# A change to a kernel

A Trainium2 kernel in Tile for eight cores. Each change is traced through the code before it is run; then its result is given, and at the end why.

## The inputs

From the reference program:

~~~python
kernel_name = 'mk_conv_attn_hybrid_d2_conv_nchw256_r2_8e67aa'
~~~

The reference program's inputs, by name, type and shape, before any split over the cores:

~~~text
x: bfloat16 [2, 128, 32, 32]
L0_conv_gn_weight: bfloat16 [128]
L0_conv_gn_bias: bfloat16 [128]
L0_conv_qkv_weight: bfloat16 [384, 128]
L0_conv_out_weight: bfloat16 [128, 128]
L0_conv_out_bias: bfloat16 [128]
L1_attn_Wk: bfloat16 [128, 128]
L1_attn_bk: bfloat16 [128]
L1_attn_Wq: bfloat16 [128, 128]
L1_attn_bq: bfloat16 [128]
L1_attn_Wv: bfloat16 [128, 128]
L1_attn_bv: bfloat16 [128]
L1_attn_Wr: bfloat16 [128, 128]
L1_attn_br: bfloat16 [128]
L1_ffn_Wr: bfloat16 [128, 8]
L1_ffn_br: bfloat16 [8]
L1_ffn_ln_g: bfloat16 [8, 128]
L1_ffn_ln_b: bfloat16 [8, 128]
L1_ffn_W1: bfloat16 [8, 128, 512]
L1_ffn_b1: bfloat16 [8, 512]
L1_ffn_W2: bfloat16 [8, 512, 128]
L1_ffn_b2: bfloat16 [8, 128]
~~~

## The kernel

This version passes the check below. Parts that the changes do not touch are left out, as marked.

~~~python
import math
import ml_dtypes
import numpy as np
import concourse.bass as bass
from concourse import mybir
AF = mybir.ActivationFunctionType
ALU = mybir.AluOpType
AX = mybir.AxisListType
BF = mybir.dt.bfloat16
F32 = mybir.dt.float32
I32 = mybir.dt.int32
RG = [list(range(8))]
EPS = 1e-5
# ... lines 14 to 16 left out
def kernel(tc, ins, outs):
    nc = tc.nc
    out = outs[0]
    PE, ACT, DVE, POOL, SP = (mybir.EngineType.PE, mybir.EngineType.Activation, mybir.EngineType.DVE,
# ... lines 21 to 25 left out
    cb = np.concatenate([eye, np.ones((128, 128), np.float32), one0, hmask], axis=1)
# ... lines 27 to 29 left out
    cfm = np.concatenate([gmask, hm4, np.full((128, 2), -0.5, np.float32), np.full((128, 1), EPS, np.float32),
                          np.full((128, 9), math.e, np.float32)], axis=1)
# ... lines 32 to 36 left out
    with (
        tc.sbuf_pool(name="const", bufs=1) as cp,
        tc.sbuf_pool(name="work", bufs=2) as wp,
        tc.psum_pool(name="psT", bufs=4) as psT,
        tc.psum_pool(name="psM", bufs=4) as psM,
    ):
        def mm_tile(shape, dt=F32):
            return psM.tile(shape, dt, name="mm", tag="mm")
        def bank(shape):
            return psT.tile(shape, F32, name="t", tag="t")
        def nosync(a, b):
            tc.add_manual_dep(a.ins, b.ins.name,
                              mybir.DependencyInfo(mybir.DependencyClass.NoSync, mybir.DependencyReason.DATA),
                              reason="engine order")
        x_sb = [cp.tile([128, 1024], BF, name=f"x{b}") for b in range(2)]
        xv = ins["x"][:].rearrange("b c h w -> b c (h w)")
        nc.sync.dma_start(out=x_sb[0][:], in_=xv[0])
        cbf = cp.tile([128, 512], BF, name="cbf_sb")
        nc.scalar.dma_start(out=cbf[:, 0:128], in_=cbf_d[:, 0:128])
        qkvw = cp.tile([128, 3, 128], BF, name="qkvw")
        nc.scalar.dma_start(out=qkvw[:], in_=ins["L0_conv_qkv_weight"][:].rearrange("(t p) c -> p t c", p=128))
        nc.scalar.preload_act_table_set("natural_log_exp_and_others")
        ident, onesb, one0b = cbf[:, 0:128], cbf[:, 128:256], cbf[:, 256:384]
        hmask3 = cbf[:, 384:512].rearrange("p (h v) -> p h v", h=8)
        rows = cp.tile([32, 128], BF, name="rows")
        nc.gpsimd.memset(rows[:], 0.0)
        row0 = cp.tile([128, 2, 128], BF, name="row0")
        nc.gpsimd.memset(row0[:], 0.0)
        cf = cp.tile([128, 144], F32, name="cf_sb")
        nc.sync.dma_start(out=cf[:], in_=cf_d[:])
        gmaskf, hm4f, mhalf, epst, etile = cf[:, 0:128], cf[:, 128:132], cf[:, 132:134], cf[:, 134:135], cf[:, 135:143]
        for i, n in enumerate(["L0_conv_gn_weight", "L0_conv_gn_bias"]):
            nc.sync.dma_start(out=rows[i : i + 1, :], in_=ins[n][:].unsqueeze(0))
        nc.sync.dma_start(out=x_sb[1][:], in_=xv[1])
        nc.sync.dma_start(out=cbf[:, 128:512], in_=cbf_d[:, 128:512])
        pid = nc.gpsimd.partition_id()
        rows2 = cp.tile([32, 128], BF, name="rows2")
        nc.gpsimd.memset(rows2[:], 0.0)
        wsm = cp.tile([128, 5, 128], BF, name="wsm")
        for i, n in enumerate(["L0_conv_out_weight", "L1_attn_Wk", "L1_attn_Wq", "L1_attn_Wv", "L1_attn_Wr"]):
            nc.sync.dma_start(out=wsm[:, i, :], in_=ins[n][:])
        nc.sync.dma_start(out=rows2[8:16, :], in_=ins["L1_ffn_ln_g"][:])
        nc.sync.dma_start(out=rows2[16:24, :], in_=ins["L1_ffn_ln_b"][:])
        w1_sb = cp.tile([128, 8, 512], BF, name="w1_sb")
        w2_sb = cp.tile([128, 8, 512], BF, name="w2_sb")
        for hf in range(2):
            nc.sync.dma_start(out=w1_sb[:, 4 * hf : 4 * hf + 4, :],
                              in_=ins["L1_ffn_W1"][4 * hf : 4 * hf + 4].rearrange("e d h -> d e h"))
        for hf in range(2):
            nc.sync.dma_start(out=w2_sb[:, 4 * hf : 4 * hf + 4, :].rearrange("p e (hc d) -> p e hc d", hc=4),
                              in_=ins["L1_ffn_W2"][4 * hf : 4 * hf + 4].rearrange("e (p hc) d -> p e hc d", hc=4))
        xo = cp.tile([128, 2, 128], BF, name="xo")
        def own(b):
            nc.gpsimd.tensor_copy(
                out=xo[:, b, :].unsqueeze(2),
                in_=x_sb[b][:].rearrange("p (d j) -> p d j", j=8)[:, :, bass.ds(pid, 1)])
        own(0)
        nc.gpsimd.dma_start(out=row0[0:1, 0, :], in_=ins["L0_conv_out_bias"][:].unsqueeze(0))
        own(1)
        nc.gpsimd.dma_start(out=row0[0:1, 1, :], in_=ins["L1_attn_bq"][:].unsqueeze(0))
        for i, n in enumerate(["L1_attn_br", "L1_attn_bv"]):
            nc.gpsimd.dma_start(out=rows2[i : i + 1, :], in_=ins[n][:].unsqueeze(0))
        esl = cp.tile([128, 2, 128], BF, name="esl")
        nc.gpsimd.dma_start(out=esl[:].rearrange("p e t -> p (e t)"), in_=esel_d[:])
        b1_sb = cp.tile([128, 512], BF, name="b1_sb")
        for g in range(4):
            nc.gpsimd.dma_start(out=b1_sb[32 * g : 32 * g + 8, :], in_=ins["L1_ffn_b1"][:])
        wr_sb = cp.tile([128, 8], BF, name="wr_sb")
        nc.gpsimd.dma_start(out=wr_sb[:], in_=ins["L1_ffn_Wr"][:])
        fbr = cp.tile([128, 8], BF, name="fbr")
        nc.gpsimd.dma_start(out=fbr[:], in_=ins["L1_ffn_br"][:].unsqueeze(0).broadcast_to([128, 8]))
        b2_sb = cp.tile([8, 128], BF, name="b2_sb")
        nc.gpsimd.dma_start(out=b2_sb[:], in_=ins["L1_ffn_b2"][:])
        ez = [cp.tile([128, 4, 2, 48], BF, name=f"ez{b}") for b in range(2)]
        va = [cp.tile([128, 8, 17], BF, name=f"va{b}") for b in range(2)]
        for b in range(2):
            nc.gpsimd.memset(ez[b][:], 0.0)
            nc.gpsimd.memset(va[b][:, :, 16:17], 1.0)
        identf = cp.tile([128, 128], F32, name="identf")
        nc.gpsimd.tensor_copy(out=identf[:], in_=ident)
# ... lines 117 to 183 stand in the diff
                    kt = 4 * i + t
# ... lines 185 to 207 stand in the diff
                                 start=(kt == 0 and h == 0), stop=(kt == 7 and h == 3))
        def normalise(po, on):
# ... lines 210 to 241 stand in the diff
            nc.vector.memset(mpad[:], 0.0)
# ... lines 243 to 249 stand in the diff
            nc.vector.tensor_tensor(out=mpad[:, :, 0:1], in0=mh[:, :, 0:1], in1=mh[:, :, 1:2], op=ALU.min)
            pm = mm_tile([128, 128], BF)
            nc.tensor.transpose(pm[:], mpad[:].rearrange("p h i -> p (h i)"), ident)
            mT = wp.tile([128, 128], BF, name="mT", bufs=1)
            nc.vector.tensor_copy(out=mT[:], in_=pm[:])
# ... lines 255 to 261 stand in the diff
                    for j in range(4):
                        kt = 4 * i + j
                        nc.tensor.matmul(t[:, j, :], lhsT=k[32 * h : 32 * h + 32, 128 * kt : 128 * kt + 128],
                                         rhs=q[32 * h : 32 * h + 32, :], start=False, stop=(j == 3))
                    nc.scalar.activation(out=pt_sb[:, 4 * i : 4 * i + 4, h, :], in_=t[:], func=AF.Exp)
            po = mm_tile([128, 4, 33])
            for h in range(4):
                pv_mm(po, pt_sb, v, h, range(8))
            normalise(po, on)
        def rstd(b, dst, var, act):
            if act:
                nc.scalar.activation(out=dst, in_=var, func=AF.Ln, bias=epst)
                nc.scalar.activation(out=dst, in_=dst, func=AF.Exp, scale=-0.5)
# ... lines 275 to 309 stand in the diff
            nc.vector.tensor_scalar(out=dg[:], in0=ident, scalar1=nm[:, 0:1], scalar2=None, op0=ALU.mult)
            nc.tensor.matmul(pkq[:, 0, :], lhsT=onesb, rhs=dg[:], start=False, stop=True)
# ... lines 312 to 317 stand in the diff
            pc = mm_tile([128, 17])
            for s in range(2):
                for qd in range(4):
# ... lines 321 to 327 stand in the diff
                (recv,) = cc.sems
# ... lines 329 to 360 stand in the diff
            nc.vector.tensor_reduce(out=cs[:].unsqueeze(2), in_=cw[:].rearrange("p s v -> p v s"), axis=AX.X, op=ALU.add)
            rz = wp.tile([128, 1], F32, name="rz")
            nc.vector.reciprocal(rz[:], cs[:, 16:17])
# ... lines 364 to 373 stand in the diff
            nc.vector.tensor_add(out=t2[:], in0=po2[:], in1=t1[:])
            st = wp.tile([128, 6], F32, name="st2")
            nc.vector.bn_stats(st[:], t2[:])
            mv = wp.tile([128, 2], F32, name="mv2")
            nc.vector.bn_aggr(mv[:], st[:])
            ve = wp.tile([128, 2], F32, name="ve2")
            nc.vector.tensor_scalar(out=ve[:, 0:1], in0=mv[:, 1:2], scalar1=1.0 + EPS, scalar2=EPS * EPS, op0=ALU.mult, op1=ALU.add)
            nc.vector.tensor_scalar(out=ve[:, 1:2], in0=mv[:, 1:2], scalar1=1.0, scalar2=EPS, op0=ALU.mult, op1=ALU.add)
# ... lines 382 to 406 stand in the diff
            nc.vector.tensor_add(out=L[:], in0=pl[:], in1=fbr[:])
            top = wp.tile([128, 8], F32, name="top")
            nc.vector.max(top[:], L[:])
            nb = wp.tile([128, 1], F32, name="nb")
            nc.vector.tensor_scalar(out=nb[:], in0=top[:, 0:1], scalar1=top[:, 1:2], scalar2=-0.5, op0=ALU.add, op1=ALU.mult)
# ... lines 412 to 470 stand in the diff
            with tc.collective(replica_groups=RG, shared_outs=[allx[:]], sems=1) as cc:
# ... lines 472 to 533 stand in the diff
~~~

## The check

Each version is built for the chip and then run in the instruction-level simulator with its race detector on. The run must end, and the outputs must be finite and agree with the reference within bounds. A version can fail by a data race, a semaphore race, a deadlock, NaN or inf, wrong values, a read of memory that it has not written, or a refusal by the build. The simulator fills memory that was never written with NaN and refuses most reads of bytes that still belong to an earlier tile. Tile gives a tile its slot at its first write; tiles of one tag take their slots in the order in which the code first writes them, while other ready work may be reordered; a deadlock over slots is found when the kernel is built. The race detector takes semaphore waits and drains, with what follows from them, as order. Queue order serves between TensorE's matmuls and transposes, except in the row-tile case below; on another engine it does not order a compute instruction's write after an earlier compute instruction's read, whatever the distance. It also counts as data races, when nothing orders them, two engines on one PSUM bank and 32-partition quadrant, reads included; two matmuls from different row tiles of one tiling mode into one bank and quadrant; and two Pool instructions in which different Q7 cores both read or both write the same 16 partitions, the cores being counted from each operand's start partition. A wait on an engine's compute instruction covers its earlier compute instructions. Most reads of SBUF or PSUM bytes last written under another tensor's name are refused, padding included.

## Change 1, to the kernel above

~~~diff
--- before.py
+++ after.py
@@ -117,67 +117,79 @@
         wrf = cp.tile([128, 8], F32, name="wrf")
         nc.gpsimd.tensor_copy(out=wrf[:], in_=wr_sb[:])
         wqkvT = cp.tile([128, 3, 128], BF, name="wqkvT")
-        pt = mm_tile([128, 3, 128], BF)
-        for t in range(3):
-            nc.tensor.transpose(pt[:, t, :], qkvw[:, t, :], ident)
-        nc.scalar.activation(
-            out=wqkvT[:].rearrange("c t (n i) -> c n t i", n=4),
-            in_=pt[:].rearrange("c t p -> c (t p)").rearrange("c (n t i) -> c n t i", n=4, t=3),
-            func=AF.Copy)
         cols = cp.tile([128, 32], F32, name="cols")
-        pt = mm_tile([128, 32], BF)
-        nc.tensor.transpose(pt[:], rows[:], ident[0:32, 0:32])
-        nc.vector.tensor_copy(out=cols[:], in_=pt[:])
         gbb = cp.tile([128, 1], BF, name="gbb")
-        nc.vector.tensor_copy(out=gbb[:], in_=cols[:, 1:2])
-        pt = mm_tile([128, 2])
-        nc.tensor.matmul(pt[:, 0:1], lhsT=wqkvT[:, 0, :], rhs=gbb[:], start=True, stop=True)
-        nc.tensor.matmul(pt[:, 1:2], lhsT=wqkvT[:, 2, :], rhs=gbb[:], start=True, stop=True)
         beta = cp.tile([128, 2], F32, name="beta")
-        nc.vector.tensor_copy(out=beta[:], in_=pt[:])
+        def s_w1():
+            pt = mm_tile([128, 3, 128], BF)
+            for t in range(3):
+                nc.tensor.transpose(pt[:, t, :], qkvw[:, t, :], ident)
+            nc.scalar.activation(
+                out=wqkvT[:].rearrange("c t (n i) -> c n t i", n=4),
+                in_=pt[:].rearrange("c t p -> c (t p)").rearrange("c (n t i) -> c n t i", n=4, t=3),
+                func=AF.Copy)
+            yield
+            pt = mm_tile([128, 32], BF)
+            nc.tensor.transpose(pt[:], rows[:], ident[0:32, 0:32])
+            nc.vector.tensor_copy(out=cols[:], in_=pt[:])
+            nc.vector.tensor_copy(out=gbb[:], in_=cols[:, 1:2])
+            yield
+            pt = mm_tile([128, 2])
+            nc.tensor.matmul(pt[:, 0:1], lhsT=wqkvT[:, 0, :], rhs=gbb[:], start=True, stop=True)
+            nc.tensor.matmul(pt[:, 1:2], lhsT=wqkvT[:, 2, :], rhs=gbb[:], start=True, stop=True)
+            nc.vector.tensor_copy(out=beta[:], in_=pt[:])
+            yield
         INV = 1.0 / math.sqrt(128.0)
-        K, V, Q, FLAG = [None] * 2, [None] * 2, [None] * 2, [None] * 2
-        def gn(b):
+        K, V, Q, XN, FLAG, ON, T1, PKQ, ALLP, QT, R2 = ([None, None] for _ in range(11))
+        PT = [cp.tile([128, 8, 4, 128], BF, name=f"pT{b}") for b in range(2)]
+        def s_gn(b):
             st = wp.tile([128, 2, 6], F32, name="gst")
-            for i in range(2):
-                nc.vector.bn_stats(st[:, i, :], x_sb[b][:, 512 * i : 512 * i + 512])
             mv = wp.tile([128, 2], F32, name="gmv")
+            nc.vector.bn_stats(st[:, 0, :], x_sb[b][:, 0:512])
+            if b == 1:
+                yield
+            nc.vector.bn_stats(st[:, 1, :], x_sb[b][:, 512:1024])
             nc.vector.bn_aggr(mv[:], st[:])
             nc.vector.scalar_tensor_tensor(out=mv[:, 1:2], in0=mv[:, 0:1], scalar=mv[:, 0:1], in1=mv[:, 1:2],
                                            op0=ALU.mult, op1=ALU.add)
+            yield
             pg = mm_tile([128, 2])
             nc.tensor.matmul(pg[:], lhsT=gmaskf, rhs=mv[:], start=True, stop=True)
+            yield
             gs = wp.tile([128, 4], F32, name="gs")
             nc.vector.tensor_copy(out=gs[:, 0:2], in_=pg[:])
             nc.vector.scalar_tensor_tensor(out=gs[:, 2:3], in0=gs[:, 0:1], scalar=gs[:, 0:1], in1=gs[:, 1:2],
                                            op0=ALU.mult, op1=ALU.subtract)
-            nc.scalar.activation(out=gs[:, 3:4], in_=gs[:, 2:3], func=AF.Ln, scale=-1.0, bias=epst)
-            nc.scalar.activation(out=gs[:, 3:4], in_=gs[:, 3:4], func=AF.Exp, scale=-0.5)
+            if b == 0:
+                nc.scalar.activation(out=gs[:, 3:4], in_=gs[:, 2:3], func=AF.Ln, scale=-1.0, bias=epst)
+                nc.scalar.activation(out=gs[:, 3:4], in_=gs[:, 3:4], func=AF.Exp, scale=-0.5)
+            else:
+                nc.gpsimd.tensor_scalar(out=gs[:, 3:4], in0=gs[:, 2:3], scalar1=-1.0, scalar2=EPS, op0=ALU.mult, op1=ALU.add)
+                nc.gpsimd.tensor_tensor(out=gs[:, 3:4], in0=gs[:, 3:4], in1=mhalf[:, 0:1], op=ALU.pow)
+            yield
             nc.vector.tensor_mul(out=gs[:, 3:4], in0=gs[:, 3:4], in1=cols[:, 0:1])
             xno = wp.tile([128, 128], BF, name="xno")
             xn = wp.tile([128, 1024], BF, name="xn")
-            for o, i in ((xn[:, 0:512], x_sb[b][:, 0:512]), (xno[:], xo[:, b, :]), (xn[:, 512:1024], x_sb[b][:, 512:1024])):
-                nc.vector.tensor_scalar(out=o, in0=i, scalar1=gs[:, 0:1], scalar2=gs[:, 3:4], op0=ALU.subtract, op1=ALU.mult)
-            return xn, xno
-        def qkv(b, xn, xno):
             q = wp.tile([128, 128], BF, name="q")
             k = wp.tile([128, 1024], BF, name="k")
             v = wp.tile([128, 8, 4, 33], BF, name="v")
             nc.gpsimd.memset(v[:, :, :, 32:33], 1.0)
-            for i in range(2):
-                pk = mm_tile([128, 512])
-                nc.tensor.matmul(pk[:], lhsT=wqkvT[:, 1, :], rhs=xn[:, 512 * i : 512 * i + 512], start=True, stop=True)
-                if b == 0 and i == 0:
-                    nc.scalar.activation(out=k[:, 512 * i : 512 * i + 512], in_=pk[:], func=AF.Copy)
-                else:
-                    nc.vector.tensor_copy(out=k[:, 512 * i : 512 * i + 512], in_=pk[:])
-                if i == 0:
-                    pq = mm_tile([128, 128])
-                    nc.tensor.matmul(pq[:], lhsT=wqkvT[:, 0, :], rhs=xno[:], start=True, stop=True)
-                    nc.vector.tensor_scalar(out=q[:], in0=pq[:], scalar1=beta[:, 0:1], scalar2=INV, op0=ALU.add, op1=ALU.mult)
-            K[b], V[b], Q[b] = k, v, q
-        def vproj(b, xn):
-            v = V[b]
+            K[b], V[b], Q[b], XN[b] = k, v, q, xn
+            ps = []
+            for o, i, w in ((xn[:, 0:512], x_sb[b][:, 0:512], 1), (xno[:], xo[:, b, :], 0), (xn[:, 512:1024], x_sb[b][:, 512:1024], 1)):
+                nc.vector.tensor_scalar(out=o, in0=i, scalar1=gs[:, 0:1], scalar2=gs[:, 3:4], op0=ALU.subtract, op1=ALU.mult)
+                p = mm_tile([128, 512 if w else 128])
+                nc.tensor.matmul(p[:], lhsT=wqkvT[:, w, :], rhs=o, start=True, stop=True)
+                ps.append(p)
+            nc.scalar.activation(out=k[:, 0:512], in_=ps[0][:], func=AF.Copy)
+            nc.vector.tensor_scalar(out=q[:], in0=ps[1][:], scalar1=beta[:, 0:1], scalar2=INV, op0=ALU.add, op1=ALU.mult)
+            if b == 0:
+                nc.scalar.activation(out=k[:, 512:1024], in_=ps[2][:], func=AF.Copy)
+            else:
+                nc.vector.tensor_copy(out=k[:, 512:1024], in_=ps[2][:])
+            yield
+        def s_v(b):
+            xn, v = XN[b], V[b]
             for i in range(2):
                 pv = mm_tile([128, 4, 128])
                 for t in range(4):
@@ -185,23 +197,44 @@
                     nc.tensor.matmul(pv[:, t, :], lhsT=xn[:, 128 * kt : 128 * kt + 128], rhs=wqkvT[:, 2, :],
                                      start=True, stop=True)
                 o, a = v[:, 4 * i : 4 * i + 4, :, 0:32], pv[:].rearrange("p t (h d) -> p t h d", h=4)
-                if i == 0:
+                if b == 0 and i == 0:
                     nc.scalar.activation(out=o, in_=a, func=AF.Copy)
                 else:
                     nc.vector.tensor_copy(out=o, in_=a)
-        def flag(b):
-            mq = wp.tile([128, 2], F32, name="mq")
+                yield
+        def s_flag(b):
+            mq = wp.tile([128, 3], F32, name="mq")
+            nc.vector.tensor_reduce(out=mq[:, 1:2], in_=K[b][:, 0:512], axis=AX.X, op=ALU.max, apply_absolute_value=True)
+            yield
+            nc.vector.tensor_reduce(out=mq[:, 2:3], in_=K[b][:, 512:1024], axis=AX.X, op=ALU.max, apply_absolute_value=True)
             nc.vector.tensor_reduce(out=mq[:, 0:1], in_=Q[b][:], axis=AX.X, op=ALU.max, apply_absolute_value=True)
-            nc.vector.tensor_reduce(out=mq[:, 1:2], in_=K[b][:], axis=AX.X, op=ALU.max, apply_absolute_value=True)
+            nc.vector.tensor_tensor(out=mq[:, 1:2], in0=mq[:, 1:2], in1=mq[:, 2:3], op=ALU.max)
             mp = wp.tile([128, 1], F32, name="mp")
             nc.vector.tensor_mul(out=mp[:], in0=mq[:, 0:1], in1=mq[:, 1:2])
+            yield
             pf = mm_tile([1, 4])
             nc.tensor.matmul(pf[:], lhsT=mp[:], rhs=hm4f, start=True, stop=True)
+            yield
             mx = wp.tile([1, 1], F32, name="mx")
             nc.vector.tensor_reduce(out=mx[:], in_=pf[:], axis=AX.X, op=ALU.max)
             fl = cp.tile([1, 1], I32, name=f"fl{b}")
             nc.vector.tensor_scalar(out=fl[:], in0=mx[:], scalar1=SAFE, scalar2=None, op0=ALU.is_gt)
-            FLAG[b] = nc.values_load(fl[:], engines=(PE, ACT, DVE))
+            FLAG[b] = fl
+            yield
+        def s_t(b):
+            k, q = K[b], Q[b]
+            for i in range(2):
+                for pr in range(2):
+                    ts = [bank([128, 4, 128]) for _ in range(2)]
+                    for j in range(4):
+                        kt = 4 * i + j
+                        for hh in range(2):
+                            h = 2 * pr + hh
+                            nc.tensor.matmul(ts[hh][:, j, :], lhsT=k[32 * h : 32 * h + 32, 128 * kt : 128 * kt + 128],
+                                             rhs=q[32 * h : 32 * h + 32, :], start=True, stop=True)
+                    for hh in range(2):
+                        nc.scalar.activation(out=PT[b][:, 4 * i : 4 * i + 4, 2 * pr + hh, :], in_=ts[hh][:], func=AF.Exp)
+                    yield
         def pv_mm(po, pt_sb, v, h, kts):
             for kt in kts:
                 nc.tensor.matmul(po[:, h, :], lhsT=pt_sb[:, kt, h, :], rhs=v[:, kt, h, :],
@@ -210,32 +243,20 @@
             rc = wp.tile([128, 4], F32, name="rc")
             nc.vector.reciprocal(rc[:].unsqueeze(2), po[:, :, 32:33])
             nc.vector.tensor_tensor(out=on[:], in0=po[:, :, 0:32], in1=rc[:].unsqueeze(2).broadcast_to([128, 4, 32]), op=ALU.mult)
-        def attn(b):
-            k, v, q = K[b], V[b], Q[b]
-            pt_sb = wp.tile([128, 8, 4, 128], BF, name="pT")
-            steps = [(pr, i) for i in range(2) for pr in range(2)]
-            for n, (pr, i) in enumerate(steps):
-                ts = [bank([128, 4, 128]) for _ in range(2)]
-                for j in range(4):
-                    kt = 4 * i + j
-                    for hh in range(2):
-                        h = 2 * pr + hh
-                        nc.tensor.matmul(ts[hh][:, j, :], lhsT=k[32 * h : 32 * h + 32, 128 * kt : 128 * kt + 128],
-                                         rhs=q[32 * h : 32 * h + 32, :], start=True, stop=True)
-                for hh in range(2):
-                    nc.scalar.activation(out=pt_sb[:, 4 * i : 4 * i + 4, 2 * pr + hh, :], in_=ts[hh][:], func=AF.Exp)
-            return pt_sb
-        def attn_pv(b, pt_sb):
-            v = V[b]
+        def s_pv(b):
             po = mm_tile([128, 4, 33])
-            for pr, i in [(pr, i) for i in range(2) for pr in range(2)]:
-                for hh in range(2):
-                    pv_mm(po, pt_sb, v, 2 * pr + hh, range(4 * i, 4 * i + 4))
+            for i in range(2):
+                for h in range(4):
+                    pv_mm(po, PT[b], V[b], h, range(4 * i, 4 * i + 4))
+                yield
             on = wp.tile([128, 4, 32], BF, name="on")
             normalise(po, on)
-            with tc.If(FLAG[b] > 0):
+            ON[b] = on
+            yield
+            fl = nc.values_load(FLAG[b][:], engines=(PE, ACT, DVE))
+            with tc.If(fl > 0):
                 attn_safe(b, on)
-            return on
+            yield
         def attn_safe(b, on):
             k, v, q = K[b], V[b], Q[b]
             mpad = wp.tile([128, 4, 32], BF, name="mpad", bufs=1)
@@ -243,7 +264,7 @@
             mh = wp.tile([128, 4, 2], F32, name="mh", bufs=1)
             for h in range(4):
                 for i in range(2):
-                    s = bank([128, 512])
+                    s = mm_tile([128, 512])
                     nc.tensor.matmul(s[:], lhsT=q[32 * h : 32 * h + 32, :], rhs=k[32 * h : 32 * h + 32, 512 * i : 512 * i + 512],
                                      start=True, stop=True)
                     nc.vector.tensor_reduce(out=mh[:, h, i : i + 1], in_=s[:], axis=AX.X, op=ALU.max, negate=True)
@@ -255,7 +276,7 @@
             pt_sb = wp.tile([128, 8, 4, 128], BF, name="pT2", bufs=1)
             for h in range(4):
                 for i in range(2):
-                    t = bank([128, 4, 128])
+                    t = mm_tile([128, 4, 128])
                     nc.tensor.matmul(t[:], lhsT=onesb[32 * h : 32 * h + 1, :],
                                      rhs=mT[32 * h : 32 * h + 1, :].unsqueeze(1).broadcast_to([1, 4, 128]),
                                      start=True, stop=False)
@@ -275,35 +296,83 @@
             else:
                 nc.vector.tensor_scalar(out=dst, in0=var, scalar1=EPS, scalar2=None, op0=ALU.add)
                 nc.gpsimd.tensor_tensor(out=dst, in0=dst, in1=mhalf[:, 0:1], op=ALU.pow)
-        def proj(b, on):
+        wsmT = cp.tile([128, 5, 128], BF, name="wsmT")
+        cols2 = cp.tile([128, 32], F32, name="cols2")
+        bvb = cp.tile([128, 1], BF, name="bvb")
+        dconst = cp.tile([128, 1], F32, name="dconst")
+        gd = cp.tile([128, 8], F32, name="gd")
+        M = cp.tile([128, 8, 128], BF, name="M")
+        wt = cp.tile([128, 8, 512], BF, name="wt")
+        woT, wkT, wrT = wsmT[:, 0, :], wsmT[:, 1, :], wsmT[:, 4, :]
+        wkqvT = wsmT[:, 1:4, :]
+        def s_w2():
+            pt = mm_tile([128, 5, 128], BF)
+            for t in range(5):
+                nc.tensor.transpose(pt[:, t, :], wsm[:, t, :], ident)
+            nc.vector.tensor_copy(out=wsmT[:], in_=pt[:])
+            yield
+            pt = mm_tile([128, 32], BF)
+            nc.tensor.transpose(pt[:], rows2[:], ident[0:32, 0:32])
+            nc.vector.tensor_copy(out=cols2[:], in_=pt[:])
+            nc.vector.tensor_copy(out=bvb[:], in_=cols2[:, 1:2])
+            nc.gpsimd.tensor_tensor(out=gd[:], in0=cols2[:, 16:24], in1=cols2[:, 8:16], op=ALU.subtract)
+            nc.gpsimd.tensor_scalar(out=gd[:], in0=gd[:], scalar1=1.0 / 128, scalar2=1.0, op0=ALU.mult, op1=ALU.mult)
+            for e in range(8):
+                nc.gpsimd.tensor_scalar(out=M[:, e, :], in0=ident, scalar1=cols2[:, 8 + e : 9 + e], scalar2=gd[:, e : e + 1],
+                                        op0=ALU.mult, op1=ALU.add)
+            yield
+            pt = mm_tile([128, 1])
+            nc.tensor.matmul(pt[:], lhsT=wrT, rhs=bvb[:], start=True, stop=True)
+            nc.vector.tensor_add(out=dconst[:], in0=pt[:], in1=cols2[:, 0:1])
+            yield
+        def s_wf():
+            for r in range(2):
+                pw = [bank([128, 512]) for _ in range(4)]
+                for g in range(4):
+                    nc.tensor.matmul(pw[g][:], lhsT=esl[32 * g : 32 * g + 8, r, :], rhs=b1_sb[32 * g : 32 * g + 8, :],
+                                     start=True, stop=False)
+                yield
+                for g in range(4):
+                    e = 4 * r + g
+                    nc.tensor.matmul(pw[g][:], lhsT=M[:, e, :], rhs=w1_sb[:, e, :], start=False, stop=True)
+                    nc.scalar.activation(out=wt[:, e, :], in_=pw[g][:], func=AF.Copy)
+                    yield
+        def s_chain(b):
             pot = mm_tile([128, 128], BF)
-            nc.tensor.transpose(pot[:], on[:].rearrange("p h d -> p (h d)"), ident)
-            oT = wp.tile([128, 128], BF, name="oT")
-            nc.vector.tensor_scalar(out=oT[:], in0=pot[:], scalar1=beta[:, 1:2], scalar2=None, op0=ALU.add)
+            nc.tensor.transpose(pot[:], ON[b][:].rearrange("p h d -> p (h d)"), ident)
             p1 = mm_tile([128, 128])
             nc.tensor.matmul(p1[:], lhsT=xo[:, b, :], rhs=ident, start=True, stop=False)
             nc.tensor.matmul(p1[:], lhsT=one0b, rhs=row0[:, 0, :], start=False, stop=False)
+            oT = wp.tile([128, 128], BF, name="oT")
+            nc.vector.tensor_scalar(out=oT[:], in0=pot[:], scalar1=beta[:, 1:2], scalar2=None, op0=ALU.add)
+            yield
             nc.tensor.matmul(p1[:], lhsT=oT[:], rhs=woT, start=False, stop=True)
             st = wp.tile([128, 6], F32, name="st1")
             nc.vector.bn_stats(st[:], p1[:])
             mv = wp.tile([128, 2], F32, name="mv1")
             nc.vector.bn_aggr(mv[:], st[:])
             rs = wp.tile([128, 1], F32, name="rs1")
-            rstd(b, rs[:], mv[:, 1:2], b == 1)
+            t1 = wp.tile([128, 128], F32, name="t1")
+            T1[b] = t1
+            if b == 1:
+                nc.scalar.activation(out=rs[:], in_=mv[:, 1:2], func=AF.Ln, bias=epst)
+                nc.scalar.activation(out=rs[:], in_=rs[:], func=AF.Exp, scale=-0.5)
+            else:
+                nc.vector.tensor_scalar(out=rs[:], in0=mv[:, 1:2], scalar1=EPS, scalar2=None, op0=ALU.add)
+                nc.gpsimd.tensor_tensor(out=rs[:], in0=rs[:], in1=mhalf[:, 0:1], op=ALU.pow)
+                nc.vector.tensor_scalar(out=t1[:], in0=p1[:], scalar1=dconst[:, 0:1], scalar2=None, op0=ALU.add)
+            yield
             tn = wp.tile([128, 128], BF, name="tn")
             nc.vector.tensor_scalar(out=tn[:], in0=p1[:], scalar1=mv[:, 0:1], scalar2=rs[:, 0:1], op0=ALU.subtract, op1=ALU.mult)
-            t1 = wp.tile([128, 128], F32, name="t1")
-            if b == 0:
-                nc.vector.tensor_scalar(out=t1[:], in0=p1[:], scalar1=dconst[:, 0:1], scalar2=None, op0=ALU.add)
-            else:
+            if b == 1:
                 nc.scalar.activation(out=t1[:], in_=p1[:], func=AF.Identity, bias=dconst[:, 0:1])
-            return t1, tn
-        def lin_a(b, tn):
+            yield
             pkT = mm_tile([128, 128])
             nc.tensor.matmul(pkT[:], lhsT=wkT, rhs=tn[:], start=True, stop=True)
             pkq = mm_tile([128, 3, 128])
             nc.tensor.matmul(pkq[:], lhsT=tn[:], rhs=wkqvT, start=True, stop=False)
             nc.tensor.matmul(pkq[:, 1, :], lhsT=one0b, rhs=row0[:, 1, :], start=False, stop=False)
+            PKQ[b] = pkq
             nm = wp.tile([128, 1], BF, name="nm")
             nc.vector.tensor_reduce(out=nm[:], in_=pkT[:], axis=AX.X, op=ALU.max, negate=True)
             dg = wp.tile([128, 128], BF, name="dg")
@@ -312,6 +381,7 @@
             pay = wp.tile([128, 18], F32, name="pay")
             nc.vector.tensor_copy(out=va[b][:, :, 0:16], in_=pkq[:, 2, :].rearrange("p (h v) -> p h v", h=8))
             nc.vector.tensor_copy(out=pay[:, 17:18], in_=nm[:])
+            yield
             nc.scalar.activation(out=ez[b][:, :, :, 0:16],
                                  in_=pkq[:, 0, :].rearrange("p (q s i) -> p q s i", q=4, s=2), func=AF.Exp)
             ezf = ez[b][:].rearrange("p q s i -> p (q s i)")
@@ -321,7 +391,8 @@
                     nc.tensor.matmul(pc[32 * qd : 32 * qd + 32, :], lhsT=ezf[:, 96 * qd + 32 * s : 96 * qd + 32 * s + 32],
                                      rhs=va[b][:, 2 * qd + s, :], start=(s == 0), stop=(s == 1))
             nc.vector.tensor_copy(out=pay[:, 0:17], in_=pc[:])
-            return pkq, pay
+            ALLP[b] = xchg(pay)
+            yield
         def xchg(pay):
             allp = wp.tile([128, 8, 18], F32, name="allp")
             with tc.collective(replica_groups=RG, shared_outs=[allp[:]], sems=1) as cc:
@@ -329,32 +400,38 @@
                 cc.remote_dma_broadcast_einops(allp[:], pay[:], remote_sem=recv, repeat="R p f -> S p R f")
                 cc.wait_inc(recv, 16, acquire=[allp[:]])
             return allp
-        def qsoft(b, pkq):
+        def s_q(b):
+            pkq = PKQ[b]
             qm = wp.tile([128, 8], F32, name="qm")
             q3 = pkq[:, 1, :].rearrange("p (h c) -> p h c", h=8)
             nc.vector.tensor_reduce(out=qm[:].unsqueeze(2), in_=q3, axis=AX.X, op=ALU.max)
             qe = wp.tile([128, 8, 16], F32, name="qe")
             nc.vector.tensor_tensor(out=qe[:], in0=q3, in1=qm[:].unsqueeze(2).broadcast_to([128, 8, 16]), op=ALU.subtract)
-            ex = nc.scalar.activation(out=qe[:], in_=qe[:], func=AF.Exp)
+            nc.scalar.activation(out=qe[:], in_=qe[:], func=AF.Exp)
+            yield
             qs = wp.tile([128, 8], F32, name="qs")
             nc.vector.tensor_reduce(out=qs[:].unsqueeze(2), in_=qe[:], axis=AX.X, op=ALU.add)
             nc.vector.reciprocal(qs[:], qs[:])
             qn = wp.tile([128, 8, 16], BF, name="qn")
             nc.vector.tensor_tensor(out=qn[:], in0=qe[:], in1=qs[:].unsqueeze(2).broadcast_to([128, 8, 16]), op=ALU.mult)
+            yield
             pqt = mm_tile([128, 128], BF)
             nc.tensor.transpose(pqt[:], qn[:].rearrange("p h c -> p (h c)"), ident)
             qT = wp.tile([128, 128], BF, name="qT")
             nc.vector.tensor_copy(out=qT[:], in_=pqt[:])
-            return qT, ex
-        def lin_b(b, allp, qT, t1):
+            QT[b] = qT
+            yield
+        def s_b(b):
+            allp, qT, t1 = ALLP[b], QT[b], T1[b]
             nM = wp.tile([128, 1], F32, name="nM")
             nc.vector.tensor_reduce(out=nM[:], in_=allp[:, :, 17], axis=AX.X, op=ALU.min)
             w = wp.tile([128, 8], F32, name="w")
+            nc.vector.tensor_scalar(out=w[:], in0=allp[:, :, 17], scalar1=-1.0, scalar2=nM[:, 0:1], op0=ALU.mult, op1=ALU.add)
             if b == 0:
-                nc.scalar.activation(out=w[:], in_=allp[:, :, 17], func=AF.Exp, scale=-1.0, bias=nM[:, 0:1])
+                nc.scalar.activation(out=w[:], in_=w[:], func=AF.Exp)
             else:
-                nc.vector.tensor_scalar(out=w[:], in0=allp[:, :, 17], scalar1=-1.0, scalar2=nM[:, 0:1], op0=ALU.mult, op1=ALU.add)
                 nc.gpsimd.tensor_tensor(out=w[:], in0=etile, in1=w[:], op=ALU.pow)
+            yield
             cw = wp.tile([128, 8, 17], F32, name="cw")
             nc.vector.tensor_tensor(out=cw[:], in0=allp[:, :, 0:17], in1=w[:].unsqueeze(2).broadcast_to([128, 8, 17]), op=ALU.mult)
             cs = wp.tile([128, 17], F32, name="cs")
@@ -364,10 +441,12 @@
             cblk = wp.tile([128, 8, 16], BF, name="cblk")
             nc.vector.scalar_tensor_tensor(out=cblk[:], in0=cs[:, 0:16].unsqueeze(1).broadcast_to([128, 8, 16]), scalar=rz[:, 0:1],
                                            in1=hmask3, op0=ALU.mult, op1=ALU.mult)
+            yield
             pa = mm_tile([128, 128])
             nc.tensor.matmul(pa[:], lhsT=cblk[:].rearrange("p h v -> p (h v)"), rhs=qT[:], start=True, stop=True)
             a_sb = wp.tile([128, 128], BF, name="a_sb")
             nc.vector.tensor_copy(out=a_sb[:], in_=pa[:])
+            yield
             po2 = mm_tile([128, 128])
             nc.tensor.matmul(po2[:], lhsT=wrT, rhs=a_sb[:], start=True, stop=True)
             t2 = wp.tile([128, 128], F32, name="t2")
@@ -382,25 +461,28 @@
             sc = wp.tile([128, 2], F32, name="sc2")
             if b == 0:
                 nc.scalar.activation(out=sc[:], in_=ve[:], func=AF.Ln)
-                lx = nc.scalar.activation(out=sc[:], in_=sc[:], func=AF.Exp, scale=-0.5)
+                nc.scalar.activation(out=sc[:], in_=sc[:], func=AF.Exp, scale=-0.5)
             else:
                 nc.gpsimd.tensor_tensor(out=sc[:, 0:1], in0=ve[:, 0:1], in1=mhalf[:, 0:1], op=ALU.pow)
                 nc.gpsimd.tensor_tensor(out=sc[:, 1:2], in0=ve[:, 1:2], in1=mhalf[:, 0:1], op=ALU.pow)
-                lx = None
+            yield
             xf = wp.tile([128, 128], BF, name="xf")
             nc.vector.tensor_scalar(out=xf[:], in0=t2[:], scalar1=mv[:, 0:1], scalar2=sc[:, 0:1], op0=ALU.subtract, op1=ALU.mult)
             pxt = mm_tile([128, 128], BF)
             nc.tensor.transpose(pxt[:], xf[:], ident)
+            u = wp.tile([128, 128], F32, name="u")
+            nc.vector.tensor_scalar(out=u[:], in0=t2[:], scalar1=mv[:, 0:1], scalar2=sc[:, 1:2], op0=ALU.subtract, op1=ALU.mult)
             xT = wp.tile([128, 128], BF, name="xT")
             nc.vector.tensor_scalar(out=xT[:], in0=pxt[:], scalar1=1.0, scalar2=None, op0=ALU.add)
-            return t2, mv, sc, xT, lx
-        def router(b, t2, mv, sc, first_gelu_after):
-            u = wp.tile([128, 128], F32, name="u")
-            nc.vector.tensor_scalar(out=u[:], in0=t2[:], scalar1=mv[:, 0:1], scalar2=sc[:, 1:2], op0=ALU.subtract, op1=ALU.mult)
+            R2[b] = [t2, u, xT, None, None]
+            yield
+        def s_r(b):
+            t2, u = R2[b][:2]
             put = mm_tile([128, 128])
             nc.tensor.transpose(put[:], u[:], identf[:])
             uT = wp.tile([128, 128], F32, name="uT")
             nc.vector.tensor_copy(out=uT[:], in_=put[:])
+            yield
             pl = mm_tile([128, 8])
             nc.tensor.matmul(pl[:], lhsT=uT[:], rhs=wrf[:], start=True, stop=True)
             L = wp.tile([128, 8], F32, name="L")
@@ -412,59 +494,52 @@
             mk = wp.tile([128, 8], F32, name="mk")
             nc.vector.tensor_scalar(out=mk[:], in0=L[:], scalar1=top[:, 1:2], scalar2=0.5, op0=ALU.is_ge, op1=ALU.mult)
             th = wp.tile([128, 8], F32, name="th")
-            ti = nc.scalar.activation(out=th[:], in_=L[:], func=AF.Tanh, bias=nb[:, 0:1])
-            for d in first_gelu_after:
-                nosync(ti, d)
+            nc.scalar.activation(out=th[:], in_=L[:], func=AF.Tanh, bias=nb[:, 0:1])
+            yield
             g = wp.tile([128, 8], F32, name="g")
             nc.vector.scalar_tensor_tensor(out=g[:], in0=th[:], scalar=1.0, in1=mk[:], op0=ALU.add, op1=ALU.mult)
+            R2[b][3] = g
             pgt = mm_tile([8, 128])
             nc.tensor.transpose(pgt[:], g[:], identf[:])
             gT = wp.tile([8, 128], BF, name="gT")
             nc.vector.tensor_copy(out=gT[:], in_=pgt[:])
+            yield
             pb = mm_tile([128, 128])
             nc.tensor.matmul(pb[:], lhsT=gT[:], rhs=b2_sb[:], start=True, stop=True)
             acc = wp.tile([128, 128], F32, name="acc")
             nc.vector.tensor_add(out=acc[:], in0=pb[:], in1=t2[:])
-            return g, acc
-        wt = cp.tile([128, 8, 512], BF, name="wt")
-        M = cp.tile([128, 8, 128], BF, name="M")
-        def wfold(r):
-            pw = [bank([128, 512]) for _ in range(4)]
-            for g in range(4):
-                nc.tensor.matmul(pw[g][:], lhsT=esl[32 * g : 32 * g + 8, r, :], rhs=b1_sb[32 * g : 32 * g + 8, :],
-                                 start=True, stop=False)
-            for g in range(4):
-                e = 4 * r + g
-                nc.tensor.matmul(pw[g][:], lhsT=M[:, e, :], rhs=w1_sb[:, e, :], start=False, stop=True)
-                if g % 2 == 0:
-                    nc.scalar.activation(out=wt[:, e, :], in_=pw[g][:], func=AF.Copy)
-                else:
-                    nc.vector.tensor_copy(out=wt[:, e, :], in_=pw[g][:])
-        def moe(b, xT, after, gacc):
-            hbs = []
-            pys = []
+            R2[b][4] = acc
+            yield
+        HB = {}
+        def s_up(b):
+            xT = R2[b][2]
             for e in range(8):
                 ph = bank([128, 4, 128])
                 for hc in range(4):
                     nc.tensor.matmul(ph[:, hc, :], lhsT=wt[:, e, :].rearrange("c (p hc) -> c hc p", hc=4)[:, hc, :], rhs=xT[:],
                                      start=True, stop=True)
-                hb = wp.tile([128, 4, 128], BF, name="hb", bufs=4)
-                gi = nc.scalar.activation(out=hb[:], in_=ph[:], func=AF.Gelu)
-                for d in after:
-                    nosync(gi, d)
-                if e == 0:
-                    g, acc = gacc()
+                hb = wp.tile([128, 4, 128], BF, name="hb", bufs=6)
+                nc.scalar.activation(out=hb[:], in_=ph[:], func=AF.Gelu)
+                HB[b, e] = hb
+                yield
+        OB = [None, None]
+        def s_dn(b):
+            for e in range(8):
+                g, acc = R2[b][3:5]
                 py = mm_tile([128, 128])
                 for hc in range(4):
-                    nc.tensor.matmul(py[:], lhsT=hb[:, hc, :], rhs=w2_sb[:, e, 128 * hc : 128 * hc + 128],
+                    nc.tensor.matmul(py[:], lhsT=HB[b, e][:, hc, :], rhs=w2_sb[:, e, 128 * hc : 128 * hc + 128],
                                      start=(hc == 0), stop=(hc == 3))
                 if e < 7:
                     nc.vector.scalar_tensor_tensor(out=acc[:], in0=py[:], scalar=g[:, e : e + 1], in1=acc[:], op0=ALU.mult, op1=ALU.add)
                 else:
                     ob = wp.tile([128, 128], BF, name="ob")
                     nc.vector.scalar_tensor_tensor(out=ob[:], in0=py[:], scalar=g[:, e : e + 1], in1=acc[:], op0=ALU.mult, op1=ALU.add)
+                    OB[b] = ob
+                yield
+        def s_out(b):
             pf = mm_tile([128, 128], BF)
-            nc.tensor.transpose(pf[:], ob[:], ident)
+            nc.tensor.transpose(pf[:], OB[b][:], ident)
             fin = wp.tile([128, 128], BF, name="fin")
             nc.vector.tensor_copy(out=fin[:], in_=pf[:])
             allx = wp.tile([128, 8, 128], BF, name="allx")
@@ -472,62 +547,36 @@
                 (recv,) = cc.sems
                 cc.remote_dma_broadcast_einops(allx[:], fin[:], remote_sem=recv, repeat="R p f -> S p R f")
                 cc.wait_inc(recv, 16, acquire=[allx[:]])
+            yield
             fo = wp.tile([128, 128, 8], BF, name="fo")
             od = out[b].rearrange("c h w -> c (h w)")
-            nc.vector.tensor_copy(out=fo[:, 0:64, :].rearrange("p d j -> p j d"), in_=allx[:, :, 0:64])
-            nc.scalar.activation(out=fo[:, 64:128, :].rearrange("p d j -> p j d"), in_=allx[:, :, 64:128], func=AF.Copy)
-            for i, eng in enumerate((nc.sync, nc.scalar)):
-                eng.dma_start(out=od[:, 512 * i : 512 * i + 512], in_=fo[:, 64 * i : 64 * i + 64, :].rearrange("p d j -> p (d j)"))
-        n0 = gn(0)
-        qkv(0, *n0)
-        pt0 = attn(0)
-        n1 = gn(1)
-        qkv(1, *n1)
-        vproj(0, n0[0])
-        flag(0)
-        wsmT = cp.tile([128, 5, 128], BF, name="wsmT")
-        pt = mm_tile([128, 5, 128], BF)
-        for t in range(5):
-            nc.tensor.transpose(pt[:, t, :], wsm[:, t, :], ident)
-        nc.vector.tensor_copy(out=wsmT[:], in_=pt[:])
-        woT, wkT, wrT = wsmT[:, 0, :], wsmT[:, 1, :], wsmT[:, 4, :]
-        wkqvT = wsmT[:, 1:4, :]
-        cols2 = cp.tile([128, 32], F32, name="cols2")
-        pt = mm_tile([128, 32], BF)
-        nc.tensor.transpose(pt[:], rows2[:], ident[0:32, 0:32])
-        nc.vector.tensor_copy(out=cols2[:], in_=pt[:])
-        bvb = cp.tile([128, 1], BF, name="bvb")
-        nc.vector.tensor_copy(out=bvb[:], in_=cols2[:, 1:2])
-        dconst = cp.tile([128, 1], F32, name="dconst")
-        pt = mm_tile([128, 1])
-        nc.tensor.matmul(pt[:], lhsT=wrT, rhs=bvb[:], start=True, stop=True)
-        nc.vector.tensor_add(out=dconst[:], in0=pt[:], in1=cols2[:, 0:1])
-        gd = cp.tile([128, 8], F32, name="gd")
-        nc.gpsimd.tensor_tensor(out=gd[:], in0=cols2[:, 16:24], in1=cols2[:, 8:16], op=ALU.subtract)
-        nc.gpsimd.tensor_scalar(out=gd[:], in0=gd[:], scalar1=1.0 / 128, scalar2=1.0, op0=ALU.mult, op1=ALU.mult)
-        for e in range(8):
-            nc.gpsimd.tensor_scalar(out=M[:, e, :], in0=ident, scalar1=cols2[:, 8 + e : 9 + e], scalar2=gd[:, e : e + 1],
-                                    op0=ALU.mult, op1=ALU.add)
-        on0 = attn_pv(0, pt0)
-        t10, tn0 = proj(0, on0)
-        pkq0, pay0 = lin_a(0, tn0)
-        allp0 = xchg(pay0)
-        pt1 = attn(1)
-        vproj(1, n1[0])
-        flag(1)
-        qT0, ex0 = qsoft(0, pkq0)
-        on1 = attn_pv(1, pt1)
-        t11, tn1 = proj(1, on1)
-        pkq1, pay1 = lin_a(1, tn1)
-        allp1 = xchg(pay1)
-        qT1, ex1 = qsoft(1, pkq1)
-        t20, mv0, sc0, xT0, lx0 = lin_b(0, allp0, qT0, t10)
-        pre = nc.scalar.preload_act_table_set("gelu_and_others")
-        nosync(pre, ex1)
-        nosync(pre, lx0)
-        t21, mv1, sc1, xT1, _ = lin_b(1, allp1, qT1, t11)
-        for r in range(2):
-            wfold(r)
-        after = [pre]
-        moe(0, xT0, after, lambda: router(0, t20, mv0, sc0, after))
-        moe(1, xT1, after, lambda: router(1, t21, mv1, sc1, after))
+            for i in range(2):
+                o, a = fo[:, 64 * i : 64 * i + 64, :].rearrange("p d j -> p j d"), allx[:, :, 64 * i : 64 * i + 64]
+                if i == 0 or b == 0:
+                    nc.vector.tensor_copy(out=o, in_=a)
+                else:
+                    nc.scalar.activation(out=o, in_=a, func=AF.Copy)
+                nc.sync.dma_start(out=od[:, 512 * i : 512 * i + 512], in_=fo[:, 64 * i : 64 * i + 64, :].rearrange("p d j -> p (d j)"))
+            yield
+        live = {}
+        def go(*names):
+            for n in names:
+                n, _, c = n.partition("*")
+                if n not in live:
+                    f, a = n.rstrip("01"), n[len(n.rstrip("01")):]
+                    live[n] = globals_[f](int(a)) if a else globals_[f]()
+                for _ in range(int(c or 1)):
+                    next(live[n], None)
+        globals_ = dict(gn=s_gn, w=s_w1, v=s_v, fl=s_flag, t=s_t, pv=s_pv, ww=s_w2, wf=s_wf, ch=s_chain, q=s_q, b=s_b,
+                        r=s_r, up=s_up, dn=s_dn, out=s_out)
+        with tc.manual_schedule(engines={PE, ACT, DVE}):
+            go("w", "gn0", "w", "gn0", "w", "gn0", "gn1", "gn0")
+            go("v0", "t0", "gn1", "v0", "t0", "gn1", "gn1", "t0", "fl0", "t0", "gn1", "pv0", "fl0", "t1", "ww", "fl0", "fl0", "t1", "ww")
+            go("pv0", "pv0", "pv0", "ch0", "ww", "v1", "ch0", "t1", "v1", "ch0", "fl1", "ch0", "fl1*3", "t1", "ch0", "pv1", "q0")
+            go("pv1*3", "wf", "ch1", "q0", "ch1", "q0", "wf", "ch1", "wf", "ch1", "wf", "ch1", "wf", "q1", "b0", "wf", "q1", "b0", "q1", "b0", "wf")
+            go("b0", "wf", "b0", "wf", "wf", "r0")
+            nc.scalar.preload_act_table_set("gelu_and_others")
+            go("b1", "up0", "r0", "up0", "b1", "r0", "up0", "r0", "dn0", "b1", "up0", "dn0", "b1", "up0", "dn0", "b1", "up0", "dn0")
+            go("up0", "dn0", "r1", "up0", "dn0", "r1", "up1", "dn0", "r1", "up1", "dn0", "r1", "up1")
+            go("dn1", "up1", "out0", "dn1", "up1", "dn1", "up1", "dn1", "up1", "dn1", "up1", "dn1", "dn1", "dn1", "out1", "out0", "out1")
+            assert all(next(g, None) is None for g in live.values())
~~~

### Trace

1. The diff in its order.
   - `s_w1`: the weight prologue becomes a generator of three steps; tag "mm".
   - `s_gn`: normalisation and k/q projection merged; three "mm" tiles at once; for b=1 two Pool instructions on `gs`.
   - `PT`: exp tiles move from `wp` to `cp`.
   - `s_v`, `s_flag`, `s_t`, `s_pv`: `mq` grows to three columns, `FLAG` holds a tile, `values_load` moves before the If.
   - `attn_safe`: `s` and `t` move from tag "t" to "mm".
   - `s_w2`, `s_wf`, `s_chain`, `s_q`, `s_b`, `s_r`, `s_up`, `s_dn`, `s_out`: mostly the old code cut by `yield`; `hb` gets bufs=6.
   - `go` lines under `manual_schedule` for PE, ACT and DVE.

2. Does every generator run to its end? The closing `next(g, None) is None` proves nothing, since a bare `yield` also gives None, so the counts are made by hand. Yields against calls: w 3/3, gn0 4/4, gn1 5/5 (1+4), v0 2/2, v1 2/2, t0 4/4, t1 4/4 (2+2), fl0 4/4, fl1 4/4 (1+3), pv0 4/4 (1+3), pv1 4/4 (1+3), ww 3/3, ch0 5/5, ch1 5/5, q0 3/3 (1+2), q1 3/3, wf 10/10 (7+3), b0 5/5 (3+2), b1 5/5, r0 4/4 (1+3), r1 4/4, up0 8/8 (6+2), up1 8/8 (3+5), dn0 8/8 (4+4), dn1 8/8, out0 2/2, out1 2/2. All are complete. Parsing also holds: "pv1*3" gives "pv1" and 3; `rstrip("01")` leaves "pv"; "w" and "ww" take no argument.

3. Does each step follow its producers? `gn0` step 4 reads `cols` and `beta`, written by w steps 2 and 3 before it. `v0` follows XN[0]. First `pv0` stands after the fourth `t0` and second `v0`; first `pv1` after the fourth `t1` and second `v1`. `t1` starts after `gn1` step 5 set K[1], Q[1]. `ch0` step 2 reads `woT` (ww 1) and `dconst` (ww 3); the third `ww` is just ahead of it. `b0` needs QT[0], ALLP[0], T1[0]: the third `q0` and fifth `ch0` are earlier. `b1` needs the third `q1`, on the fourth `go` line. First `up0` follows `b0` step 5 and the tenth `wf`. First `dn0` comes after `r0` step 4 and three `up0`. `dn1` starts after `r1` step 4. OB[0] is set by the eighth `dn0`, before `out0`. No list entry is read as None.

4. Can tag "mm", four slots, fill with tiles whose readers come later? `gn0` step 2 leaves `pg`; w step 3 adds `pt`: two. `gn0` step 4 holds three. `gn1` step 4 reads its `pg` before step 5 takes three. From first `pv0` on `po` stays: ww's `pt` comes and goes, `pf` of `fl0` lives over one call: two live. `po` ends at `pv0` step 3. `ch0` step 1 has `pot` and `p1`; `pot` ends in that step by `oT`; `p1` plus ww's `pt` or `pv` makes two. `tn` ends `p1`; then `pkT`, `pkq`; `pkq` stays with `pf`, then `pc`, then `po` of `pv1`; `q0` step 1 ends `pkq`. In the next row `p1` of ch1 stands with `pqt`, later `pkq` with `pc`. From b0 on every tile ends in its own step. Maximum is three, so a free slot always exists.

5. What of the If, whose body now draws on "mm"? At `pv0` step 4, `po` has been read by `normalise` and no other "mm" tile is live. At `pv1` step 4, `q0` step 1 has already read `pkq0`. Inside, `s` is read by the reduce, `pm` by the copy, `t` by the Exp, and `po` by `normalise`; four slots suffice. The change of tag is in fact needed around `wf`, but the first `wf` follows `pv1*3`, so no conflict exists either way.

6. Tag "t", four slots: `s_t` takes two banks and ends both by Exp. `wf` call 1 takes four; calls 2 to 5 end them; call 6 takes four again, ended by calls 7 to 10. No `t` or `up` call falls between: `t1` ends on the third line and `up0` starts on the sixth. It closes.

7. `hb` bufs=6: with `up` index 6 (seventh `up0`) four `dn0` are already issued; index 8 (first `up1`) after six; index 10 after eight. At most three stay unread, so a slot is always free. Growth is two 1 KiB slots, and `PT` replaces `pT` at equal size.

8. PSUM rules. `po`: `start=(kt == 0 and h == 0)` clears the bank once; order is h0 kt0-3 through h3, then kt4-7, so every other head finds clear bits, overwrites, then adds, as the Trainium skill's PSUM page describes for `first_mm` on the first matmul only. `p1` stays open over a `yield`, but owns its bank. `s_t` puts row tiles 2pr and 2pr+1 in separate banks, and a bank is reused only after its Exp. `s` in "mm" changes row tile with h, each behind a DVE read. `pw[g]` mixes an 8-row tile and a full 128-row matmul, two tiling modes, on one queue. ACT and DVE both read `p1` in ch1 and both read `pkq`; these pairs are one tensor, which the bank tracker serialises.

9. New operands. `nc.gpsimd.tensor_scalar(out=gs[:, 3:4], in0=gs[:, 2:3]...)` and the pow use SBUF only; the Trainium skill's GPSIMD page bars PSUM alone. Both start at partition 0, so each Q7 core keeps its own partitions. Value: gs[2] is mean² − E[x²], times −1 plus EPS is var+eps, raised to −0.5: equal to Ln/Exp. `w`: −allp+nM then Exp equals the old fused form. `mq[:, 1:2]` becomes the maximum of two halves, both written first. The loop `(…, 1), (…, 0), (…, 1)` selects the k, q, k weights rightly. `u` uses sc column 1, written in step 4.

10. Activation tables: could an Exp or Ln land after the gelu preload? After it stand `b1` (pow on Pool), `r` (Tanh), `up` (Gelu), `dn` (no activation) and `out` (Copy). `q1`, `b0` and both If bodies are before. No wrong set is met.

11. Collectives: four, each opened and closed inside one generator step, in the same trace order on all cores; `allp` and `allx` have two slots and two users each, so no buffer is reused under a remote write. The printed trace is itself a valid order of all dependencies, so Pool and SP waits cannot close a cycle with it. How `manual_schedule` treats an If is not printed and is left aside.

12. No fault is found. The riskiest new access is the move of `s` and `t` of `attn_safe` into "mm" while other tiles cross yields; it closes because `go` calls `q0` step 1, the last read of `pkq`, before `pv1*3`. The forecast is a pass, with the builder's handling of the manual order as the remaining doubt.

Verdict before the run: it passes the check (chance of passing: 82 in 100).

### Result

The version passed the check.

## Why change 1 passed

A near version deadlocked:

~~~text
concourse.bass_interp.DeadlockException: Deadlock detected!
Tile t_712 (needed by I-708, BassTileConditionalBlock from kernel.py::257) is waiting for a slot of tag 't' (without tag= or offset=, a tile's tag is its name) of pool 'psT' (bufs=4); all of that tag's slots are held by t_675, t_676, t_677, t_678.
If the tiles on a line above must be live at the same time, raise bufs= for their tag or give some of them another tag.
Core 0, ins I-835, InstMatmult from kernel.py::342 deadlocked waiting for instruction I-833, InstTensorTensor from kernel.py::245 to complete in instruction I-835
[cut]
~~~

From that version to this one:

~~~diff
--- before.py
+++ after.py
@@ -265,5 +265,5 @@
             for h in range(4):
                 for i in range(2):
-                    s = bank([128, 512])
+                    s = mm_tile([128, 512])
                     nc.tensor.matmul(s[:], lhsT=q[32 * h : 32 * h + 32, :], rhs=k[32 * h : 32 * h + 32, 512 * i : 512 * i + 512],
                                      start=True, stop=True)
@@ -277,5 +277,5 @@
             for h in range(4):
                 for i in range(2):
-                    t = bank([128, 4, 128])
+                    t = mm_tile([128, 4, 128])
                     nc.tensor.matmul(t[:], lhsT=onesb[32 * h : 32 * h + 1, :],
                                      rhs=mT[32 * h : 32 * h + 1, :].unsqueeze(1).broadcast_to([1, 4, 128]),
@@ -572,10 +572,11 @@
         with tc.manual_schedule(engines={PE, ACT, DVE}):
             go("w", "gn0", "w", "gn0", "w", "gn0", "gn1", "gn0")
-            go("v0", "t0", "gn1", "v0", "t0", "gn1", "gn1", "t0", "fl0", "t0", "gn1", "pv0", "fl0", "t1", "ww", "fl0", "fl0", "t1")
-            go("pv0", "pv0", "pv0", "ch0", "v1", "ww", "ch0", "t1", "ww", "v1", "ch0", "fl1", "ch0", "fl1*3", "t1", "ch0", "pv1", "q0")
-            go("wf", "pv1*3", "ch1", "q0", "ch1", "q0", "wf", "ch1", "wf", "ch1", "wf", "ch1", "wf", "q1", "b0", "wf", "q1", "b0", "q1", "b0", "wf")
-            go("b0*2", "wf", "b0", "wf", "wf", "r0")
+            go("v0", "t0", "gn1", "v0", "t0", "gn1", "gn1", "t0", "fl0", "t0", "gn1", "pv0", "fl0", "t1", "ww", "fl0", "fl0", "t1", "ww")
+            go("pv0", "pv0", "pv0", "ch0", "ww", "v1", "ch0", "t1", "v1", "ch0", "fl1", "ch0", "fl1*3", "t1", "ch0", "pv1", "q0")
+            go("pv1*3", "wf", "ch1", "q0", "ch1", "q0", "wf", "ch1", "wf", "ch1", "wf", "ch1", "wf", "q1", "b0", "wf", "q1", "b0", "q1", "b0", "wf")
+            go("b0", "wf", "b0", "wf", "wf", "r0")
             nc.scalar.preload_act_table_set("gelu_and_others")
-            go("wf", "b1", "up0", "r0", "up0", "b1", "r0", "up0", "r0", "dn0", "b1", "up0", "dn0", "b1", "up0", "dn0", "b1", "up0", "dn0", "b1")
+            go("b1", "up0", "r0", "up0", "b1", "r0", "up0", "r0", "dn0", "b1", "up0", "dn0", "b1", "up0", "dn0", "b1", "up0", "dn0")
             go("up0", "dn0", "r1", "up0", "dn0", "r1", "up1", "dn0", "r1", "up1", "dn0", "r1", "up1")
             go("dn1", "up1", "out0", "dn1", "up1", "dn1", "up1", "dn1", "up1", "dn1", "up1", "dn1", "dn1", "dn1", "out1", "out0", "out1")
+            assert all(next(g, None) is None for g in live.values())
~~~

Every tile that an If arm allocates must be able to get a slot before work placed after that If frees one. The riskiest spot is `tc.If(fl > 0)` in `pv1` step 4, beside the first `wf` step, which takes all four "t" slots in `pw = [bank([128, 512]) for _ in range(4)]` and frees them only in its next four steps, at the Exp-free `AF.Copy` reads.

The near version called `"wf", "pv1*3"` and its arm wrote `s = bank([128, 512])`. The message names a conditional block that waits for `t_712` of tag 't' while `t_675` to `t_678` hold all slots; by the code the holders are the four `pw`, since every other user of tag 't' before that If ends its banks in its own step, and `t_712` is an `s`, the first tile of that tag in the arm. The remaining `wf` steps stood after the If in the manual order, so nothing freed a slot. `pv0`'s If precedes every `wf`, so the If is `pv1`'s.

Two of this version's differences touch that cycle (the others move or drop calls elsewhere and add an assert): `"pv1*3", "wf"` puts `wf` behind the If, and `s` and `t` use `mm_tile`, whose four slots hold no unread tile there. By the code either change alone removes this cycle; neither alone was run. The message gives the block's wait and the four holders; that only later work would free them is read from the manual order.

On a chip. No chip run of this version is shown, and a pass in the simulator leaves that open.

The trace in hindsight. Steps 5 and 6 decided it: `wf` holds all four banks and first runs after `pv1*3`. Step 5 is false in "The change of tag is in fact needed around `wf`": with this order the "t" slots are free at the If, as its own next words concede. The yield and call counts and the `hb` maximum of three recount correctly. Step 11 left the If's treatment open; the near run shows an If waiting as a unit for its slots.

To carry over. When a manual order interleaves generator steps around a conditional, list the slots held across yields at that point and compare them, per tag, with what the arm allocates.
